# A change to a kernel

A Trainium2 kernel in raw Bass. Each change is traced through the code before it is run; then its result is given, and at the end why.

## The inputs

From the reference program:

~~~python
kernel_name = 'mk_conv_preact_d2_conv_nchw512_r2_d25f9b'
_drawn_inputs = setup_inputs
def setup_inputs(seed: int=0):
    np.random.seed(seed)
    _w = jnp.asarray
    def _rec_inputs():
        import jax
        import jax.numpy as jnp
        _gk = jax.random.key(seed)
        x = -0.0001546 + 1 * jax.random.normal(jax.random.fold_in(_gk, 1), (8, 256, 64, 64), jnp.float32)
        return x
    x = _rec_inputs()
    def _L0_conv_setup():
        import jax, jax.numpy as jnp
        import numpy as np
        WS = 8
        SHIFT = 4
        HEADS = 16
        key = jax.random.key(seed)
        k1, k2, k3 = jax.random.split(key, 3)
        x = jax.random.normal(k1, (16, 256, 64, 64), dtype=jnp.float32)
        w = jax.random.normal(k2, (HEADS, WS * WS, WS * WS), dtype=jnp.float32) * 0.02
        b = jax.random.normal(k3, (HEADS, WS * WS), dtype=jnp.float32) * 0.02
        return {'x': x, 'w': w, 'b': b}
    _L0_conv_all = _L0_conv_setup()
    _L0_conv_in = {k: v for k, v in _L0_conv_all.items() if k in ('w', 'b')}
    del _L0_conv_all
    def _L1_conv_setup():
        import jax, jax.numpy as jnp
        from jax import lax
        import numpy as np
        DIM = 8
        BN_EPS = 1e-05
        ATT_EPS = 1e-15
        key = jax.random.key(seed)
        ks = jax.random.split(key, 6)
        B, C, H, W = (2, 256, 64, 64)
        total_dim = 256
        c3 = 3 * total_dim
        x = jax.random.normal(ks[0], (B, C, H, W), dtype=jnp.float32)
        w_qkv = jax.random.normal(ks[1], (c3, C), dtype=jnp.float32) * 0.02
        w_dw = jax.random.normal(ks[2], (c3, 1, 5, 5), dtype=jnp.float32) * 0.05
        w_pw = jax.random.normal(ks[3], (c3, 8, 1, 1), dtype=jnp.float32) * 0.1
        w_proj = jax.random.normal(ks[4], (256, 2 * total_dim), dtype=jnp.float32) * 0.02
        bn_gamma = jnp.ones((256,), jnp.float32)
        bn_beta = jnp.zeros((256,), jnp.float32)
        bn_mean = jnp.zeros((256,), jnp.float32)
        bn_var = jnp.ones((256,), jnp.float32)
        return {'x': x, 'w_qkv': w_qkv, 'w_dw': w_dw, 'w_pw': w_pw, 'w_proj': w_proj, 'bn_gamma': bn_gamma, 'bn_beta': bn_beta, 'bn_mean': bn_mean, 'bn_var': bn_var}
    _L1_conv_all = _L1_conv_setup()
    _L1_conv_in = {k: v for k, v in _L1_conv_all.items() if k in ('w_qkv', 'w_dw', 'w_pw', 'w_proj', 'bn_gamma', 'bn_beta', 'bn_mean', 'bn_var')}
    del _L1_conv_all
    return {'x': x, 'L0_conv_w': _L0_conv_in['w'], 'L0_conv_b': _L0_conv_in['b'], 'L1_conv_w_qkv': _L1_conv_in['w_qkv'], 'L1_conv_w_dw': _L1_conv_in['w_dw'], 'L1_conv_w_pw': _L1_conv_in['w_pw'], 'L1_conv_w_proj': _L1_conv_in['w_proj'], 'L1_conv_bn_gamma': _L1_conv_in['bn_gamma'], 'L1_conv_bn_beta': _L1_conv_in['bn_beta'], 'L1_conv_bn_mean': _L1_conv_in['bn_mean'], 'L1_conv_bn_var': _L1_conv_in['bn_var']}
def setup_inputs(seed=0):
    import zlib
    import numpy as np
    out = dict(_drawn_inputs(seed))
    spreads = {'L1_conv_bn_gamma': (1.0, 0.6),
     'L1_conv_bn_beta': (0.0, 0.1),
     'L1_conv_bn_mean': (0.0, 0.1),
     'L1_conv_bn_var': (1.0, 0.6)}
    factors = {'L0_conv_b': 2.844,
     'L1_conv_w_qkv': 8.0,
     'L1_conv_w_dw': 8.0,
     'L1_conv_w_pw': 8.0,
     'L1_conv_w_proj': 8.0}
    for name, (base, spread) in spreads.items():
        noise = np.random.default_rng([zlib.crc32(name.encode()), seed]).standard_normal(out[name].shape)
        drawn = base * np.exp(spread * noise) if base else spread * noise
        out[name] = jnp.asarray(drawn.astype(out[name].dtype))
    for name, factor in factors.items():
        out[name] = (out[name] * factor).astype(out[name].dtype)
    return out
~~~

## The kernel

This version passes the check below. Parts that the changes do not touch are left out, as marked.

~~~python
from contextlib import ExitStack
import concourse.bass as bass
from concourse import mybir
F32 = mybir.dt.float32
F32R = mybir.dt.float32r
ALU = mybir.AluOpType
ACT = mybir.ActivationFunctionType
AX = mybir.AxisListType
P = 128
B, C, H, W = 8, 256, 64, 64
CT = C // P
GN_CH = 8
GN_EPS = 1e-5
WS, SHIFT, MIX_HEADS = 8, 4, 16
MIX_CH = C // MIX_HEADS
# ... lines 16 to 18 left out
WR = 3
GROUPS = WIN_ROWS // WR
GP = WR * PAIRS
FILLS = (GP + 1) // 2
D = 8
AH = 32
HT = P // D
QT = 6
NB = 16
# ... lines 28 to 35 left out
SQ = 32
NSQ = P // SQ
VS = SQ + 1
def at_least(eng, sem, value):
    if isinstance(value, int) and value <= 0:
        return
    eng.wait_ge(sem, value)
class Own:
    def __init__(self, eng, start):
        self.eng, self.start = eng, start
    def wait_ge(self, sem, value):
# ... lines 47 to 52 stand in the diff
        body(i, False)
    body(B // 2 - 1, True)
class Chain:
    def __init__(self, eng, sem):
        self.eng, self.sem, self.base, self.n = eng, sem, 0, 0
# ... lines 58 to 63 left out
        last = dve.bn_stats(bst[:, ct, k, :], x[:, ct, 512 * k:512 * k + 512])
# ... lines 65 to 106 left out
    sem = {n: sem_of(f"{tag}_{n}") for n in ("moments", "group_sum", "var", "std", "scale", "scaled", "chain")}
    return T, sem
def make_constants(nc, ctx, two_phases, K):
    def sb(name, shape, dt=F32):
        return ctx.enter_context(nc.sbuf_tensor(name, shape, dt))
    K["ident"] = sb("ident", [P, P])
# ... lines 113 to 131 left out
    K["w_qkv"] = two_phases.enter_context(nc.sbuf_tensor("wq_raw", [P, QT, C], F32))
# ... lines 133 to 156 left out
def window_mixing(nc, K, x_in, w_mix, b_mix, w_qkv, w_dw, x1_dram, taps_dram):
    with ExitStack() as ctx:
        def sb(name, shape, dt=F32):
            return ctx.enter_context(nc.sbuf_tensor(name, shape, dt))
        def psum(name, shape):
            return ctx.enter_context(nc.psum_tensor(name, shape, F32))
        def sem(name):
            return ctx.enter_context(nc.semaphore(name))
# ... lines 165 to 185 left out
        t_ps = psum("t_ps", [P, 3, 512])
# ... lines 187 to 198 left out
        t_full, t_taken = sem("t_full"), sem("t_taken")
        m_full, m_taken, m_taken_act = sem("m_full"), sem("m_taken"), sem("m_taken_act")
        k_full, k_taken = sem("k_full"), sem("k_taken")
# ... lines 202 to 209 left out
        block = ctx.enter_context(nc.Block())
        @block.sync
        def _(sp):
            load_matrices(sp, 0)
            sp.dma_start(b_raw[:, :], b_mix[:, :]).then_inc(b_loaded, 16)
            for t in range(QT):
                src = w_qkv.rearrange("(h k c) i -> k h c i", k=3, c=D)[t // 2, HT * (t % 2):HT * (t % 2) + HT, :, :]
                sp.dma_start(K["w_qkv"][:, t, :], src).then_inc(K["wq_loaded"], 16)
                rows = w_dw.rearrange("(h k c) i y x -> k h c (i y x)", k=3, c=D)[t // 2, HT * (t % 2):HT * (t % 2) + HT, :, :]
# ... lines 219 to 268 left out
        def _(act):
# ... lines 270 to 277 left out
            def normal_pieces(b, par):
                strips = [(0, 1, SHIFT, 16)] + [(q, q + 1, 0, 16) for q in range(1, PAIRS - 1)] + [(PAIRS - 1, PAIRS, 0, SHIFT)]
                for ct in range(CT):
                    for q0, q1, c0, c1 in strips:
                        x0 = 16 * q0 + c0 - SHIFT
                        src = x[par][:, ct, :].rearrange("p (h w) -> p h w", w=W)[:, :, x0:x0 + c1 - c0]
# ... lines 284 to 350 left out
        def _(pe):
# ... lines 352 to 363 left out
            def turn(b, g):
                for f in range(FILLS):
                    n = FILLS * g + f
                    at_least(pe, t_taken, N_T * b + n - 2)
                    for a in range(2 * f, min(2 * f + 2, GP)):
                        wy, q = WR * g + a // PAIRS, a % PAIRS
                        for ct in range(CT):
                            o = (a - 2 * f) * C + ct * P
                            last = pe.transpose(t_ps[:, n % 3, o:o + P],
                                                xpad[:, ct, q, WS * wy:WS * wy + WS, :].rearrange("p r c -> p (r c)"), K["ident"][:, :])
                    last.then_inc(t_full, 1)
# ... lines 375 to 399 left out
            def body(i, last_body):
                for par in range(2):
# ... lines 402 to 407 left out
                    rows = {3 + 2 * r: (lambda r=r: turn_back(b, 0, par, r)) for r in range(WR)}
# ... lines 409 to 420 left out
        def _(dve):
# ... lines 422 to 450 left out
            def add_bias(b, g, par, between={}):
                for hp in range(MIX_HEADS // 2):
# ... lines 453 to 462 left out
                    src = m_ps[:, n % 2, 0:2 * GP * MIX_CH].rearrange("p (h a c) -> p h a c", h=2, c=MIX_CH)
                    bb = bias[:, 2 * hp:2 * hp + 2].unsqueeze(2).unsqueeze(3).broadcast_to([P, 2, GP, MIX_CH])
                    dve.tensor_tensor(out, src, bb, ALU.add).then_inc(m_taken, 1)
            def add_row(b, g, par, r):
# ... lines 467 to 473 left out
                for u in range(3):
# ... lines 475 to 485 left out
                    last.then_inc(k_taken, 1)
# ... lines 487 to 503 left out
def projections(nc, K, x1_dram, qkv_dram, qr_dram, w_pw, bn_in, taps_dram, sorted_dram):
    with ExitStack() as ctx:
        def sb(name, shape, dt=F32):
            return ctx.enter_context(nc.sbuf_tensor(name, shape, dt))
        def psum(name, shape):
            return ctx.enter_context(nc.psum_tensor(name, shape, F32))
        def sem(name):
            return ctx.enter_context(nc.semaphore(name))
        NCH = 8
# ... lines 513 to 519 left out
        wl = sb("wql", [P, CT, QT * P], F32R)
        stage = sb("stage", [P, 4, QT, 2, PN])
# ... lines 522 to 528 stand in the diff
        mv = K["p_mv"]
        T, ns = K["p_norm"]
        o_ps = psum("o_ps", [P, 3, 512])
        t_ps = psum("pt_ps", [P, 2, 512])
        vk_ps = psum("vk_ps", [P, 2, 512])
        stat_ps = psum("pstat_ps", [P, 4])
        w_loaded, w_turned, w_split = K["wq_loaded"], sem("wq_turned"), sem("wq_split")
        zeroed = sem("zeroed")
        x_loaded = [sem(f"x1_loaded{i}") for i in range(2)]
        xn_ready, x_free = sem("pxn_ready"), sem("px_free")
# ... lines 539 to 545 stand in the diff
        stored = K["qkv_stored"]
        counted = sem("p_counted")
# ... lines 548 to 560 left out
        block = ctx.enter_context(nc.Block())
        @block.sync
        def _(sp):
            for t in range(QT):
                rows = w_pw.rearrange("(h k o) c y x -> k h o (c y x)", k=3, o=D)[t // 2, HT * (t % 2):HT * (t % 2) + HT, :, :]
                sp.dma_start(K["pw_raw"][:, t, :], rows).then_inc(K["pw_loaded"], 16)
# ... lines 567 to 570 left out
            for p in range(NPH):
                src = taps_dram.rearrange("t (h c) p n -> p c (t h) n", c=D)[p, :, :, :]
                sp.dma_start(sorted_dram[D * p:D * p + D, :, :], src).then_inc(K["taps_sorted"], 16)
# ... lines 574 to 577 left out
            def body(i, last):
                for par in range(2):
                    b = 2 * i + par
                    for n in range(NCH):
                        c = place(n)
                        p0 = 4 * ((n // 2 + 2) % 4) + 2 * ((n + 1) % 2)
                        own.wait_ge(staged, NCH * b + n + 1)
# ... lines 585 to 587 left out
                        own.wait_ge(q_ready, NCH * b + n + 1)
                        own.wait_ge(q_ready_v, NCH * b + n + 1)
# ... lines 590 to 598 left out
            at_least(eng, stored[place(n)], 16 * QT * (2 * b + uses(n)))
        def queries_copied(eng, b, n):
# ... lines 601 to 615 stand in the diff
                            last = pool.tensor_copy(inside(t, n), dense(kv[:, n % 2, j, :]))
                        last.then_inc(staged, 1)
                        pool.wait_ge(q_ready, NCH * b + n + 1)
                        pool.wait_ge(q_ready_v, NCH * b + n + 1)
                        at_least(pool, K["qr_stored"][n % 2], 32 * (4 * b + n // 2))
                        pool.tensor_tensor(tick[:, 4 + n % 4:5 + n % 4], K["ident"][:, 0:1], K["ident"][:, 1:2], ALU.add)
# ... lines 622 to 625 left out
        @block.scalar
        def _(act):
            for f in range(3):
                act.wait_ge(w_turned, f + 1)
                act.activation(wh[:, :, P * 2 * f:P * 2 * f + 2 * P], t_ps[:, f % 2, :].rearrange("p (c m) -> p c m", c=CT),
                               ACT.Copy).then_inc(w_split, 1)
                act.wait_ge(w_split, 2 * f + 2)
            def split(b, n, par):
# ... lines 634 to 637 left out
                for ct in range(CT):
                    src = x1[par][:, ct, :].rearrange("p (y py x px) -> p py px y x", py=4, x=NB, px=4)[:, py, px:px + 2, :, :]
                    last = act.activation(dense(xn[:, n % 2, ct, :]), src, ACT.Identity, bias=T["nb"][:, ct:ct + 1],
# ... lines 641 to 643 left out
                if n == NCH - 1:
                    act.activation(T["used"][:, 0:1], T["nb"][:, 0:1], ACT.Copy).then_inc(ns["scaled"], 1)
                at_least(act, o_full, QT * (NCH * b + n - 1))
                act.activation(xh[:, n % 2, :, :], xn[:, n % 2, :, :], ACT.Copy).then_inc(xh_ready, 1)
            def body(i, last_body):
                for par in range(2):
                    b = 2 * i + par
                    split(b, 0, par)
                    for n in range(NCH):
# ... lines 653 to 671 stand in the diff
                            act.wait_ge(zeroed, 3)
                        stage_free(act, b, n)
                        queries_copied(act, b, n)
                        act.activation(inside(0, n), dense(o_ps[:, 1, :]), ACT.Copy).then_inc(q_ready, 1)
# ... lines 676 to 685 left out
        @block.tensor
        def _(pe):
            pe.wait_ge(w_loaded, 16 * QT)
            for f in range(3):
                at_least(pe, w_split, 2 * (f - 1))
                for ct in range(CT):
                    for j in range(2):
                        last = pe.transpose(t_ps[:, f % 2, P * (2 * ct + j):P * (2 * ct + j) + P],
                                            w_raw[:, 2 * f + j, P * ct:P * ct + P], K["ident"][:, :])
# ... lines 695 to 732 stand in the diff
                if n == 0:
                    at_least(pe, vk_taken, 2 * b)
# ... lines 735 to 741 stand in the diff
            def body(i, last_body):
                for par in range(2):
                    b = 2 * i + par
# ... lines 745 to 757 stand in the diff
                            for link in norm_group_sums(pe, b + 1, T, mv, stat_ps, K["gavg"], ns):
                                link()
            over_image_pairs(pe, body)
        @block.vector
        def _(dve):
            chain = Chain(dve, ns["chain"])
            for f in range(3):
                dve.wait_ge(w_split, 2 * f + 1)
                hi = wh[:, :, P * 2 * f:P * 2 * f + 2 * P]
                dve.tensor_tensor(wl[:, :, P * 2 * f:P * 2 * f + 2 * P], t_ps[:, f % 2, :].rearrange("p (c m) -> p c m", c=CT),
                                  hi.bitcast(F32), ALU.subtract).then_inc(w_split, 1)
            def moments(b, par, i, quarter):
# ... lines 770 to 773 left out
                if quarter == 3:
                    dve.wait_ge(counted, 4 * b)
                    dve.tensor_copy(T["t1"][:, 0:1], K["ident"][:, 0:1])
# ... lines 777 to 780 left out
            dve.memset(stage[:, 2:4, :, :, :], 0.0).then_inc(zeroed, 1)
            dve.wait_ge(zeroed, 3)
# ... lines 783 to 786 left out
            def body(i, last_body):
                for par in range(2):
# ... lines 789 to 792 left out
                    for n in range(NCH):
                        if n + 1 < NCH:
                            split(b, n + 1)
                        if n == NCH - 1:
# ... lines 797 to 811 stand in the diff
                        dve.tensor_copy(inside(1, n), dense(o_ps[:, 2, :])).then_inc(q_ready_v, 1)
                        if nxt and 2 <= n < 6:
# ... lines 814 to 816 left out
                    dve.wait_ge(vk_full, NCH * (b + 1))
                    at = bass.ds(image(i, par), 1)
                    dve.tensor_tensor(diag[:, :, :], vk_ps[:, :, 0:SQ], K["sqmask"][:, :].unsqueeze(1).broadcast_to([P, 2, SQ]),
                                      ALU.mult).then_inc(vk_taken, 1)
                    dve.tensor_copy(K["vk"][:, 0:2, at, D:D + 1], vk_ps[:, :, SQ:VS].unsqueeze(3)).then_inc(vk_taken, 1)
                    dve.wait_ge(vk_taken, 2 * b + 1)
                    dve.tensor_reduce(K["vk"][:, 0:2, at, 0:D], diag[:, :, :].rearrange("p t (a d) -> p t d a", d=D).unsqueeze(2),
# ... lines 824 to 830 left out
def convolved_heads(nc, K, w_proj, sorted_dram, qkv_dram, yq_dram):
    with ExitStack() as ctx:
        def sb(name, shape, dt=F32):
            return ctx.enter_context(nc.sbuf_tensor(name, shape, dt))
        def psum(name, shape):
            return ctx.enter_context(nc.psum_tensor(name, shape, F32))
        def sem(name):
            return ctx.enter_context(nc.semaphore(name))
        IMG = 4
# ... lines 840 to 859 left out
        m2s = sb("m2s", [P, 2, 512])
        qy = sb("qy", [P, 2, IMG * POS])
# ... lines 862 to 868 stand in the diff
        t_ps = psum("yt_ps", [P, 2, 512])
        vk_ps = psum("yvk_ps", [P, 2, 512])
# ... lines 871 to 878 left out
        m_full, m2_out, y_made, q_out = sem("m_full"), sem("m2_out"), sem("y_made"), sem("q_out")
        kt_full, vt_full = sem("kt_full"), sem("vt_full")
        k_taken, v_taken = sem("yk_taken"), sem("yv_taken")
        vk_full, diag_ready = sem("yvk_full"), sem("diag_ready")
# ... lines 883 to 886 left out
        block = ctx.enter_context(nc.Block())
# ... lines 888 to 897 left out
        def rows(ap):
# ... lines 899 to 937 left out
        def _(act):
            act.wait_ge(pw_loaded, 16 * QT)
            act.activation(pw_rep[:, :, :, :], pw_raw[:, :, :].unsqueeze(2).broadcast_to([P, QT, NPH, D]), ACT.Copy)\
                .then_inc(pw_ready, 1)
            act.wait_ge(turned, 1)
            act.activation(pw[:, 0:4 * HT, :].rearrange("p g o -> p (g o)"), c_ps[:, 0, :], ACT.Copy).then_inc(pw_ready, 1)
            act.activation(pw[:, 4 * HT:6 * HT, :].rearrange("p g o -> p (g o)"), c_ps[:, 1, 0:2 * P], ACT.Copy)\
# ... lines 945 to 947 left out
            def weights_high(h, par):
                act.wait_ge(w_prod, 2 * (h + 1))
                at_least(act, m_full, 9 * STEPS * (h - 1))
                act.activation(wh[par][:, :, :, :], wprod[:, :, :, :], ACT.Copy).then_inc(w_hi, 1)
            def high(s, kind, slot):
# ... lines 953 to 955 left out
                act.activation(rows(dh[kind][:, DIRECT, :]), column(kind, 1), ACT.Copy).then_inc(hi_direct, 1)
                act.wait_ge(diff_ready, u + 1)
                act.activation(dh[kind][:, 0:2, :], diff[slot][:, :, :], ACT.Copy).then_inc(hi_ready, 1)
            def middle(s, kind, at, slot):
                u = 3 * s + kind
                act.wait_ge(m_full, 3 * u + 1)
                at_least(act, y_made, 2 * (u - 1))
                act.activation(m2s[:, slot, :], c_ps[:, at, :], ACT.Copy).then_inc(m2_out, 1)
# ... lines 964 to 978 stand in the diff
            high(0, 2, 0)
            def body(i, last):
                for hp, h, j, s in steps_of(i):
                    end = last and hp == 1
                    more = not (end and j == STEPS - 1)
                    first = isinstance(s, int) and s == 0
                    odd = (STEPS * hp + j) % 2
# ... lines 986 to 993 stand in the diff
                        high(s + 1, 0, 1 - odd)
                        high(s + 1, 1, odd)
# ... lines 996 to 1007 stand in the diff
            act.wait_ge(pr_turned, 2)
            act.activation(K["spread"][:, :, :].rearrange("p t c -> p (t c)"), t_ps[:, 0, :], ACT.Copy).then_inc(pr_ready, 1)
        @block.tensor
        def _(pe):
            pe.wait_ge(pw_ready, 1)
            for t in range(QT):
                dst = c_ps[:, t // 4, P * (t % 4):P * (t % 4) + P]
                last = pe.transpose(dst, pw_rep[:, t, :, :].rearrange("p a c -> p (a c)"), K["ident"][:, :])
# ... lines 1016 to 1022 stand in the diff
                        pe.wait_ge(lo_direct, u + 1)
                        at_least(pe, y_made, 2 * (u - 1))
                    elif m == 1:
                        pe.wait_ge(lo_ready, u + 1)
                        at_least(pe, m2_out, u)
                    else:
                        at_least(pe, y_made, 2 * u - 1)
                    k = 0
                    for dy in range(2):
# ... lines 1032 to 1064 stand in the diff
                for hp, h, j, s in steps_of(i):
# ... lines 1066 to 1083 stand in the diff
            pe.wait_ge(pr_scaled, 1)
            for kt in range(KT):
                for o in range(CT):
                    n0 = C * (kt % 2) + P * o
                    last = pe.transpose(c_ps[:, kt // 2, n0:n0 + P], prs[:, o, P * kt:P * kt + P], K["ident"][:, :])
            last.then_inc(pr_turned, 1)
            pe.wait_ge(pr_scaled, 3)
            for t in range(KT):
                last = pe.transpose(t_ps[:, 0, P * t:P * t + P], pick[:, t, :, :].rearrange("p a c -> p (a c)"), K["ident"][:, :])
# ... lines 1093 to 1099 left out
        @block.vector
        def _(dve):
# ... lines 1102 to 1147 left out
            def outputs(s, kind, hp, j, slot, dst):
# ... lines 1149 to 1151 left out
                dve.tensor_tensor(dst[:, 0:IMG * POS:2], c_ps[:, bank(hp, j, kind, 1), :], m2s[:, slot, :], ALU.add)\
                    .then_inc(y_made, 1)
                dve.wait_ge(m_full, 3 * u + 3)
                dve.tensor_tensor(dst[:, 1:IMG * POS:2], m2s[:, slot, :], c_ps[:, bank(hp, j, kind, 2), :], ALU.subtract)\
                    .then_inc(y_made, 1)
            def keep_diagonal(h, j, s):
                at = sums[:, bass.ds(h, 1), IMG * j:IMG * j + IMG, :]
                prod = vk_ps[:, :, 0:2 * VS].rearrange("p a (b n) -> p a b n", b=2)
                kept = diag[:, :, :]
                dve.wait_ge(vk_full, 2 * s + 2)
# ... lines 1162 to 1171 left out
            dve.memset(vT[:, :, :, :, SQ:VS], 1.0).then_inc(init, 1)
# ... lines 1173 to 1194 left out
            def body(i, last):
                for hp, h, j, s in steps_of(i):
# ... lines 1197 to 1206 left out
                        differences(s + 1, 0, 1 - odd)
                    if j == 0 and not end:
# ... lines 1209 to 1215 stand in the diff
                        low(s + 1, 0, 1 - odd)
# ... lines 1217 to 1223 stand in the diff
                        low(s + 1, 1, odd)
                        differences(s + 1, 2, 1 - odd)
# ... lines 1226 to 1238 left out
def output(nc, K, x1_dram, qr_dram, yq_dram, out_dram):
    with ExitStack() as ctx:
        def sb(name, shape, dt=F32):
            return ctx.enter_context(nc.sbuf_tensor(name, shape, dt))
        def psum(name, shape):
            return ctx.enter_context(nc.psum_tensor(name, shape, F32))
        def sem(name):
            return ctx.enter_context(nc.semaphore(name))
        UNITS, NCH = 4, 8
        HEADS = KT * HT
# ... lines 1249 to 1265 left out
        zeroed = sem("ks_zeroed")
# ... lines 1267 to 1277 left out
        block = ctx.enter_context(nc.Block())
# ... lines 1279 to 1351 left out
        def _(act):
            def high(g, c, n, tp):
                act.wait_ge(q_scaled, 4 * g + 2 * tp + c + 1)
                at_least(act, z_full, 2 * (2 * g + c - 1))
                act.activation(parity_of(qh, n, tp), parity(n, tp), ACT.Copy).then_inc(qh_ready, 1)
# ... lines 1357 to 1398 left out
        def _(pe):
# ... lines 1400 to 1424 left out
            def to_channels(g, r, tp):
# ... lines 1426 to 1429 left out
                for m, half_of in enumerate((rh, rl)):
                    for c in range(2):
                        for h in range(2):
                            rows = slice(HEADS * c + 32 * h, HEADS * c + 32 * h + 32)
# ... lines 1434 to 1480 left out
        def _(dve):
# ... lines 1482 to 1485 left out
            def tables(b, par):
                at = K["vk"][:, :, bass.ds(b, 1), :]
# ... lines 1488 to 1511 left out
            def scale(g, u, tp):
                dve.wait_ge(bc_full, 2 * g + tp + 1)
                for c in range(2):
                    at = parity(2 * u + c, tp)
# ... lines 1516 to 1534 left out
            def body(i, last_body):
                for b, par, u, g, nxt in units_of(i, last_body):
                    more = nxt or u < UNITS - 1
                    ahead = nxt or u < UNITS - 2
# ... lines 1539 to 1559 left out
        K = {}
# ... lines 1561 to 1596 left out
~~~

## The check

Each version is built for the chip and then run in the instruction-level simulator with its race detector on. The run must end, and the outputs must be finite and agree with the reference within bounds. A version can fail by a data race, a semaphore race, a deadlock, NaN or inf, wrong values, a read of memory that it has not written, or a refusal by the build. The simulator fills memory that was never written with NaN and refuses most reads of bytes that still belong to an earlier tile.

## Change 1, to the kernel above

~~~diff
--- before.py
+++ after.py
@@ -47,6 +47,12 @@
         if not isinstance(value, int):
             self.eng.wait_ge(self.start, 1)
         self.eng.wait_ge(sem, value)
+HP = P // 2
+def turn_halves(pe, ident, ps, at, block):
+    for r in range(2):
+        rows = slice(HP * r, HP * r + HP)
+        last = pe.transpose(ps[:, r, HP * at:HP * at + HP], block[rows, :], ident[rows, rows])
+    return last
 def over_image_pairs(eng, body):
     body(0, False)
     with eng.Fori(1, B // 2 - 1) as i:
@@ -522,7 +528,7 @@
         kv = sb("kv", [P, 2, 4, 512])
         qs = sb("qs", [P, 2, 2, 512])
         kT = sb("kT", [P, 2, 4, P])
-        vT = sb("vT", [P, 2, 4, NSQ, VS])
+        vT = sb("vT", [P, 2, 2, 4, NSQ // 2, VS])
         tick = sb("ptick", [P, 8])
         diag = sb("pdiag", [P, 2, SQ])
         bst = sb("pbst", [P, CT, 8, 6])
@@ -539,7 +545,7 @@
         xh_ready, xl_ready = sem("xh_ready"), sem("xl_ready")
         o_full = sem("o_full")
         kv_ready, q_ready = sem("kv_ready"), sem("q_ready")
-        kv_ready_v, q_ready_v = sem("kv_ready_v"), sem("q_ready_v")
+        q_ready_v = sem("q_ready_v")
         staged, qs_ready = sem("staged"), sem("qs_ready")
         t_full, k_turned, v_turned = sem("pt_full"), sem("k_turned"), sem("v_turned")
         vk_full, vk_taken = sem("vk_full"), sem("vk_taken")
@@ -601,15 +607,14 @@
             at_least(eng, qs_ready, NCH * b + n - (1 if n % 4 >= 2 else 5))
         @block.gpsimd
         def _(pool):
-            pool.memset(vT[:, :, :, :, SQ:VS], 1.0).then_inc(zeroed, 1)
+            pool.memset(vT[:, :, :, :, :, SQ:VS].rearrange("p u r a q c -> p (u r a q) c"), 1.0).then_inc(zeroed, 1)
             pool.memset(stage[:, 0:2, :, :, :], 0.0).then_inc(zeroed, 1)
             pool.wait_ge(zeroed, 3)
             def body(i, last_body):
                 for par in range(2):
                     b = 2 * i + par
                     for n in range(NCH):
-                        pool.wait_ge(kv_ready, 2 * (NCH * b + n + 1))
-                        pool.wait_ge(kv_ready_v, 2 * (NCH * b + n + 1))
+                        pool.wait_ge(kv_ready, 4 * (NCH * b + n + 1))
                         stage_free(pool, b, n)
                         pool.tensor_tensor(tick[:, n % 4:n % 4 + 1], K["ident"][:, 0:1], K["ident"][:, 1:2], ALU.add)
                         for j, t in enumerate((2, 4, 3, 5)):
@@ -653,19 +658,15 @@
                         if n + 1 < NCH:
                             split(b, n + 1, par)
                         o0 = QT * (NCH * b + n)
-                        def key(u):
-                            act.wait_ge(o_full, o0 + 2 * u + 1)
-                            if u == 0:
-                                at_least(act, staged, NCH * b + n - 1)
-                                at_least(act, t_full, 4 * (NCH * b + n - 1))
-                            act.activation(kv[:, n % 2, 2 * u, :], o_ps[:, (2 * u) % 3, :], ACT.Copy).then_inc(kv_ready, 1)
                         def turned(u):
-                            act.wait_ge(t_full, 4 * (NCH * b + n) + 2 * u + 1)
+                            act.wait_ge(t_full, 2 * (NCH * b + n) + u + 1)
                             at_least(act, vk_full, NCH * b + n)
-                            act.activation(kT[:, u, :, :].rearrange("p a c -> p (a c)"), t_ps[:, 0, :], ACT.Relu)\
+                            act.activation(kT[:, u, :, :].rearrange("p a (r c) -> p r a c", r=2),
+                                           t_ps[:, :, 0:4 * HP].rearrange("p r (a c) -> p r a c", a=4), ACT.Relu)\
                                 .then_inc(k_turned, 1)
-                        key(0)
-                        key(1)
+                            act.activation(vT[:, u, :, :, :, 0:SQ].rearrange("p r a q c -> p r (a q) c"),
+                                           t_ps[:, :, 4 * HP:8 * HP].rearrange("p r (a c) -> p r a c", c=SQ), ACT.Copy)\
+                                .then_inc(v_turned, 1)
                         turned(0)
                         act.wait_ge(o_full, o0 + 5)
                         if isinstance(b, int) and b == 0 and n == 0:
@@ -695,38 +696,38 @@
                 last.then_inc(w_turned, 1)
             pe.wait_ge(w_split, 6)
             pe.wait_ge(zeroed, 3)
-            def product(b, n, j):
+            def product(b, n, j, ahead=None):
                 t = TILES[j]
                 if j == 0:
-                    at_least(pe, kv_ready_v, 2 * (NCH * b + n))
-                    at_least(pe, q_ready, NCH * b + n)
+                    at_least(pe, kv_ready, 4 * (NCH * b + n))
                 if j == 1:
                     at_least(pe, q_ready, NCH * b + n)
                 if j == 2:
                     at_least(pe, q_ready_v, NCH * b + n)
                 if j == 3:
-                    pe.wait_ge(kv_ready, 2 * (NCH * b + n) + 1)
+                    pe.wait_ge(kv_ready, 4 * (NCH * b + n) + 1)
                 if j == 4:
-                    pe.wait_ge(kv_ready_v, 2 * (NCH * b + n) + 1)
+                    pe.wait_ge(kv_ready, 4 * (NCH * b + n) + 2)
                 if j == 5:
-                    pe.wait_ge(kv_ready, 2 * (NCH * b + n) + 2)
+                    pe.wait_ge(kv_ready, 4 * (NCH * b + n) + 3)
                 k = 0
                 for ct in range(CT):
                     for w, xx in ((wh, xh), (wl, xh), (wh, xl)):
+                        if k == 5 and ahead is not None:
+                            ahead()
                         last = pe.matmul(o_ps[:, j % 3, :], w[:, ct, P * t:P * t + P], xx[:, n % 2, ct, :],
                                          start=(k == 0), stop=(k == 5))
                         k += 1
                 last.then_inc(o_full, 1)
-            def turn(b, n, u):
+            def turn_ready(b, n, u):
                 at_least(pe, k_turned, 2 * (NCH * b + n) + u)
                 at_least(pe, v_turned, 2 * (NCH * b + n) + u)
-                pe.wait_ge(kv_ready, 2 * (NCH * b + n) + u + 1)
-                pe.wait_ge(kv_ready_v, 2 * (NCH * b + n) + u + 1)
+                pe.wait_ge(kv_ready, 4 * (NCH * b + n) + 2 * u + 2)
+            def turn(u, n):
                 for s in range(2):
                     for a in range(4):
-                        last = pe.transpose(t_ps[:, s, P * a:P * a + P], kv[:, n % 2, 2 * u + s, P * a:P * a + P],
-                                            K["ident"][:, :])
-                    last.then_inc(t_full, 1)
+                        last = turn_halves(pe, K["ident"], t_ps, 4 * s + a, kv[:, n % 2, 2 * u + s, P * a:P * a + P])
+                last.then_inc(t_full, 1)
             def sum_vk(b, n, u):
                 pe.wait_ge(k_turned, 2 * (NCH * b + n) + u + 1)
                 pe.wait_ge(v_turned, 2 * (NCH * b + n) + u + 1)
@@ -735,7 +736,7 @@
                 for a in range(4):
                     for q in range(NSQ):
                         ch = slice(SQ * q, SQ * q + SQ)
-                        last = pe.matmul(vk_ps[ch, u, 0:VS], kT[:, u, a, ch], vT[:, u, a, q, :],
+                        last = pe.matmul(vk_ps[ch, u, 0:VS], kT[:, u, a, ch], vT[:, u, q // 2, a, q % 2, :],
                                          start=(n == 0 and a == 0), stop=(n == NCH - 1 and a == 3))
                 if u == 1:
                     last.then_inc(vk_full, 1)
@@ -745,13 +746,14 @@
                     for n in range(NCH):
                         pe.wait_ge(xh_ready, NCH * b + n + 1)
                         pe.wait_ge(xl_ready, NCH * b + n + 1)
-                        for j in range(3):
-                            product(b, n, j)
-                        turn(b, n, 0)
+                        product(b, n, 0)
+                        product(b, n, 1)
+                        product(b, n, 2, lambda: turn_ready(b, n, 0))
+                        turn(0, n)
                         product(b, n, 3)
                         sum_vk(b, n, 0)
-                        product(b, n, 4)
-                        turn(b, n, 1)
+                        product(b, n, 4, lambda: turn_ready(b, n, 1))
+                        turn(1, n)
                         product(b, n, 5)
                         sum_vk(b, n, 1)
                         if n == 6 and not (last_body and par == 1):
@@ -797,15 +799,11 @@
                             dve.wait_ge(xn_ready, NCH * (b + 1))
                             dve.tensor_copy(T["t1"][:, 0:1], K["ident"][:, 0:1]).then_inc(x_free, 1)
                         o0 = QT * (NCH * b + n)
-                        for u in range(2):
-                            dve.wait_ge(o_full, o0 + 2 * u + 2)
-                            if u == 0:
-                                at_least(dve, staged, NCH * b + n - 1)
-                            dve.tensor_copy(kv[:, n % 2, 2 * u + 1, :], o_ps[:, (2 * u + 1) % 3, :]).then_inc(kv_ready_v, 1)
-                            dve.wait_ge(t_full, 4 * (NCH * b + n) + 2 * u + 2)
-                            at_least(dve, vk_full, NCH * b + n)
-                            dve.tensor_copy(vT[:, u, :, :, 0:SQ], t_ps[:, 1, :].rearrange("p (a q c) -> p a q c", a=4, c=SQ))\
-                                .then_inc(v_turned, 1)
+                        at_least(dve, staged, NCH * b + n - 1)
+                        at_least(dve, t_full, 2 * (NCH * b + n - 1))
+                        for j in range(4):
+                            dve.wait_ge(o_full, o0 + j + 1)
+                            dve.tensor_copy(kv[:, n % 2, j, :], o_ps[:, j % 3, :]).then_inc(kv_ready, 1)
                         dve.wait_ge(o_full, o0 + 6)
                         stage_free(dve, b, n)
                         queries_copied(dve, b, n)
@@ -862,7 +860,7 @@
         ky = sb("ky", [P, IMG * POS])
         vy = sb("vy", [P, IMG * POS])
         kT = sb("ykT", [P, 2, 4, P])
-        vT = sb("yvT", [P, 2, 4, NSQ, VS])
+        vT = sb("yvT", [P, 2, 8, NSQ // 2, VS])
         diag = sb("diag", [P, IMG, SQ])
         sums = sb("sums", [P, AH, B, D + 1])
         c_ps = psum("c_ps", [P, 4, 512])
@@ -964,15 +962,16 @@
             def relu_q(s, j):
                 act.wait_ge(y_made, 6 * s + 2)
                 act.activation(qy[:, j % 2, :], qy[:, j % 2, :], ACT.Relu).then_inc(q_out, 1)
-            def take_k(s, pair):
-                act.wait_ge(kt_full, 2 * s + pair + 1)
-                at_least(act, vk_full, 2 * (s - 1) + pair + 1)
-                act.activation(kT[:, pair, :, :].rearrange("p a c -> p (a c)"), t_ps[:, pair, :], ACT.Relu).then_inc(k_taken, 1)
-            def take_v(s, pair):
-                act.wait_ge(vt_full, 2 * s + pair + 1)
-                at_least(act, vk_full, 2 * (s - 1) + pair + 1)
-                act.activation(vT[:, pair, :, :, 0:SQ], t_ps[:, pair, :].rearrange("p (a q c) -> p a q c", a=4, c=SQ), ACT.Copy)\
-                    .then_inc(v_taken, 1)
+            def take_k(s):
+                act.wait_ge(kt_full, s + 1)
+                at_least(act, vk_full, 2 * s)
+                act.activation(kT[:, :, :, :].rearrange("p u a (r c) -> p r (u a) c", r=2),
+                               t_ps[:, :, :].rearrange("p r (a c) -> p r a c", c=HP), ACT.Relu).then_inc(k_taken, 1)
+            def take_v(s):
+                act.wait_ge(vt_full, s + 1)
+                at_least(act, vk_full, 2 * s)
+                act.activation(vT[:, :, :, :, 0:SQ].rearrange("p r a q c -> p r (a q) c"),
+                               t_ps[:, :, :].rearrange("p r (a c) -> p r a c", c=SQ), ACT.Copy).then_inc(v_taken, 1)
             high(0, 0, 0)
             weights_high(0, 0)
             high(0, 1, 1)
@@ -986,8 +985,7 @@
                     middle(s, 0, bank(hp, j, 0, 0), odd)
                     if not first:
                         high(s, 2, odd)
-                        for pair in range(2):
-                            take_v(s - 1, pair)
+                        take_v(s - 1)
                     middle(s, 1, bank(hp, j, 1, 0), 1 - odd)
                     relu_q(s, j)
                     if more:
@@ -996,12 +994,10 @@
                     middle(s, 2, bank(hp, j, 2, 0), odd)
                     if j == 0 and not end:
                         weights_high(h + 1, 1 - hp)
-                    for pair in range(2):
-                        take_k(s, pair)
+                    take_k(s)
             over_head_pairs(act, body)
             s = AH * STEPS - 1
-            for pair in range(2):
-                take_v(s, pair)
+            take_v(s)
             act.wait_ge(pr_turned, 1)
             act.activation(K["projT"][:, :, :].rearrange("p k c -> p (k c)"), c_ps[:, 0:2, :].rearrange("p a n -> p (a n)"),
                            ACT.Copy).then_inc(pr_ready, 1)
@@ -1016,7 +1012,7 @@
             last.then_inc(turned, 1)
             pe.wait_ge(pw_ready, 3)
             pe.wait_ge(init, 1)
-            def convolve(s, hp, j, kind):
+            def convolve(s, hp, j, kind, ahead=None):
                 u = 3 * s + kind
                 for m, (part, slot) in enumerate(PRODUCTS):
                     if m == 0:
@@ -1032,33 +1028,32 @@
                         o = (1 - dy) * P
                         for w, d in ((wh, dh), (wl, dh), (wh, dl)):
                             cells = d[kind][:, slot, :].rearrange("p (b n) -> p b n", b=IMG)
+                            if m == 2 and k == 5 and ahead is not None:
+                                ahead()
                             last = pe.matmul(c_ps[:, bank(hp, j, kind, m), :], w[hp][:, kind, part, o:o + P],
                                              cells[:, :, HALF * dy:HALF * dy + HALF * NB], start=(k == 0), stop=(k == 5))
                             k += 1
                     last.then_inc(m_full, 1)
-            def turn(s, src, kind, pair, taken, before, full):
-                pe.wait_ge(y_made, 2 * (3 * s + kind) + 2)
-                at_least(pe, taken, before)
-                for a in range(4):
-                    o = 512 * pair + P * a
-                    last = pe.transpose(t_ps[:, pair, P * a:P * a + P], src[:, o:o + P], K["ident"][:, :])
+            def k_ready(s):
+                pe.wait_ge(y_made, 2 * (3 * s + 1) + 2)
+                at_least(pe, v_taken, s)
+            def v_ready(s):
+                pe.wait_ge(y_made, 2 * (3 * s + 2) + 2)
+                pe.wait_ge(k_taken, s + 1)
+            def turn(src, full):
+                for a in range(8):
+                    last = turn_halves(pe, K["ident"], t_ps, a, src[:, P * a:P * a + P])
                 last.then_inc(full, 1)
-            def turn_k(s):
-                for pair in range(2):
-                    turn(s, ky, 1, pair, v_taken, 2 * (s - 1) + pair + 1, kt_full)
-            def turn_v(s):
-                for pair in range(2):
-                    turn(s, vy, 2, pair, k_taken, 2 * s + pair + 1, vt_full)
             def sum_vk(s, pair):
-                pe.wait_ge(k_taken, 2 * s + pair + 1)
-                pe.wait_ge(v_taken, 2 * s + pair + 1)
+                pe.wait_ge(k_taken, s + 1)
+                pe.wait_ge(v_taken, s + 1)
                 at_least(pe, diag_ready, 2 * s)
                 for b in range(2):
                     for half in range(2):
                         a = 2 * b + half
                         for q in range(NSQ):
                             ch = slice(SQ * q, SQ * q + SQ)
-                            last = pe.matmul(vk_ps[ch, pair, VS * b:VS * b + VS], kT[:, pair, a, ch], vT[:, pair, a, q, :],
+                            last = pe.matmul(vk_ps[ch, pair, VS * b:VS * b + VS], kT[:, pair, a, ch], vT[:, q // 2, 4 * pair + a, q % 2, :],
                                              start=(half == 0), stop=(half == 1))
                 last.then_inc(vk_full, 1)
             def body(i, last):
@@ -1066,18 +1061,19 @@
                     prev = not isinstance(s, int) or s >= 1
                     if j == 0:
                         pe.wait_ge(w_lo, h + 1)
-                    convolve(s, hp, j, 0)
+                    convolve(s, hp, j, 0, (lambda: v_ready(s - 1)) if prev else None)
                     if prev:
-                        turn_v(s - 1)
+                        turn(vy, vt_full)
                     convolve(s, hp, j, 1)
                     if prev:
                         for pair in range(2):
                             sum_vk(s - 1, pair)
-                    convolve(s, hp, j, 2)
-                    turn_k(s)
+                    convolve(s, hp, j, 2, lambda: k_ready(s))
+                    turn(ky, kt_full)
             over_head_pairs(pe, body)
             s = AH * STEPS - 1
-            turn_v(s)
+            v_ready(s)
+            turn(vy, vt_full)
             for pair in range(2):
                 sum_vk(s, pair)
             pe.wait_ge(y_made, 6 * s + 6)
@@ -1209,7 +1205,7 @@
                         weights(h + 1)
                     if j == STEPS - 1 and not end:
                         weights_low(h + 1, 1 - hp)
-                    at_least(dve, kt_full, 2 * s)
+                    at_least(dve, kt_full, s)
                     outputs(s, 1, hp, j, 1 - odd, ky)
                     if more:
                         low_direct(s + 1, 0)
@@ -1217,7 +1213,7 @@
                         differences(s + 1, 1, odd)
                     if not isinstance(s, int) or s >= 1:
                         keep_diagonal(h if j else h - 1, (j - 1) % STEPS, s - 1)
-                    at_least(dve, vt_full, 2 * s)
+                    at_least(dve, vt_full, s)
                     outputs(s, 2, hp, j, odd, vy)
                     if more:
                         low_direct(s + 1, 1)
~~~

### Trace

1. Hunks in order.
   - New `HP = 64` and `turn_halves`: two 64-row transposes, half r into bank r of `ps`.
   - Projections: `vT` becomes [P,2,2,4,2,33]; `kv_ready_v` is removed; the memset view and the pool wait change.
   - ACT loses `key`, and `turned` now drains both kT and vT.
   - PE: `product` waits, the `ahead` hook, `turn_ready`/`turn`, `sum_vk` indexing, body order.
   - DVE: makes all four kv copies.
   - Heads: `vT` becomes [P,2,8,2,33]; `take_k`/`take_v` handle both pairs at once; `convolve` gets `ahead`; `turn` covers 8 blocks; `kt_full`/`vt_full`/`k_taken`/`v_taken` now count one per step; two DVE waits are rescaled.

2. Is the half transpose legal and correct? `pe.transpose(ps[:, r, HP*at:HP*at+HP], block[rows, :], ident[rows, rows])` has input [64,128] and identity [64,64], both starting at partition 0 or 64, and output [128,64]. `ident[64:128, 64:128]` is the diagonal block, hence an identity. Row halves are different row tiles. The Trainium skill's PSUM page says that two row tiles writing one bank x quadrant at once collide. Here r=0 always goes to bank 0 and r=1 to bank 1, at every call site. The full-height matmuls of `product`, `sum_vk` and `convolve` around them write `o_ps`, `vk_ps` or `c_ps`, which are other banks. The collision does not arise.

3. One increment sits on the last r=1 transpose. The TensorE page of the Trainium skill states that matmuls complete in program order, tiles included, so `t_full` covers all 16 transposes.

4. Projections layout. `turn(u,n)`: s=0 uses at=0..3 (columns 0..255), s=1 uses at=4..7 (columns 256..511); the last slice is 448:512, within the bank. kT: input [P,2,4,64]; output `p r a c` of [P,4,128] is [P,2,4,64], so element (r,a,c) goes to channel 64r+c of block a. vT: 256 columns as 8x32, index 2a+q'; the output merges (a q) with strides 66 and 33, which merges cleanly, giving [P,2,8,32]. `sum_vk` reads `vT[:, u, q//2, a, q%2, :]`: q=3 gives r=1, q'=1, channels 96..127, matching kT's `ch`. Each operand has three free dims. The ones memset merges (u r a q) with strides 528, 264, 66, 33, giving 32 columns of one element. All 33 columns are therefore written.

5. ACT writes vT before its own `zeroed` wait at n=0. Could that meet the pool memset? The bytes differ (0:32 against 32:33), and PE waits `zeroed` 3 before any turn, while ACT waits `t_full`. The order exists anyway.

6. Counts for kv, with N = NCH*b+n. DVE adds 4 per chunk, alone on `kv_ready`. N=0: copies follow `o_full` 1,2,3,4. For N=2, kv slot 0 is reused: `staged >= 1` means the pool finished chunk 0; `t_full >= 2` means both turns of chunk 0 ended. For N=63: staged 62, t_full 124, the same relation. The pool waits `4*(N+1)`, all four copies. The index mapping j=0..3 to kv 0..3 matches the former u/odd mapping.

7. `o_ps` banks. Product 0 (bank 0) follows chunk N-1's j=3 copy: `kv_ready 4N`. Product 1 (bank 1) waits `q_ready N`, the ACT read of j=4. Product 2 (bank 2) waits `q_ready_v N`. Products 3, 4, 5 wait 4N+1, 4N+2, 4N+3, the copies of j=0,1,2. Does removing `q_ready` from j=0 expose anything? Bank 0 is never read by the query copies, so no.

8. `t_ps` reuse. Turn 0 waits `k_turned`/`v_turned` at 2N, turn 1 at 2N+1, and ACT increments both once per `turned`. ACT waits `t_full 2N+u+1`. Overwriting kT/vT waits `vk_full N`, meaning chunk N-1's sums are finished. The startup weight transposes are drained by `w_split 6`.

9. Can the early waits inside products lock? At product 2, `kv_ready 4N+2` needs only products 0 and 1. At product 4, `4N+4` needs products 2 and 3, and `k_turned 2N+1` needs `turned(0)`, which ACT runs before `act.wait_ge(o_full, o0 + 5)`. Product 4's missing increment is thus not needed by its own wait. DVE's loop waits only up to o0+4 before its sixth-product wait. ACT's `split(b,n+1)` waits `o_full 6N`, already reached. No cycle. The position of `turned(1)` is among omitted lines 676-685; the printed lines show nothing that contradicts it.

10. Removed DVE waits on `t_full` and `vk_full` guarded `t_ps` and vT only; both accesses moved to ACT, which has both waits. The image-end DVE read still waits `vk_full NCH*(b+1)`.

11. Heads layout. `turn` runs a=0..7 and fills 512 columns in each of two banks. `take_k`: t_ps as [P,2,8,64]; kT `(u a)` strides 512 and 128 merge to 8. `take_v`: [P,2,16,32] on both sides, strides 66 and 33. `sum_vk` reads block `4*pair+a`, half `q//2`. The five-index memset still fits [P,2,8,2,33]. The vT total of 528 floats is unchanged.

12. Heads counts, step s. PE inside convolve(s,0): `v_ready(s-1)` is `y_made 6s`, `k_taken s`. Both come from step s-1, whose convolutions and key turn are already issued. Then the value turn gives `vt_full s`; `take_v(s-1)` waits exactly s, and `vk_full 2(s-1)`. `sum_vk(s-1)` waits both taken at s, raising `vk_full` to 2s. Inside convolve(s,2): `k_ready(s)` is `y_made 6s+4`, `v_taken s`. The first needs outputs(s,1), fed by convolve(s,1) and `middle(s,1)`; ACT passes `take_v(s-1)` before that. `take_k(s)` waits `kt_full s+1`, `vk_full 2s`. s=0: prev is false, `v_taken 0` is skipped, kt_full 1. s=1: y_made 6, k_taken 1. The last step ends with `v_ready(s)`, turn and sums, matched by the final `take_v(s)`.

13. Source reuse: outputs(s,1) overwrites ky after `kt_full s`, the turn of s-1; outputs(s,2) overwrites vy after `vt_full s`. DVE's outputs(s,1) depends on no increment held back by convolve(s,2). `keep_diagonal(s-1)` needs `vk_full 2s`, raised before convolve(s,2). No circular wait. The final `pick` transposes into t_ps follow `sum_vk`'s `v_taken s+1`, so ACT has drained those banks.

14. Weighing: layouts, bank ownership and every rescaled count agree. The riskiest new access is the pair of row-tiled transposes, closed by `ps[:, r, ...]` giving each row tile its own bank. The remaining doubt is omitted lines using a changed name and the builder's treatment of half-height transposes. The forecast is a pass.

Verdict before the run: it passes the check (chance of passing: 88 in 100).

### Result

The version passed the check. It also gave the right result on a Trainium2 chip.

## Why change 1 passed

A near version failed with a data race:

~~~text
PsumBankConflict: PSUM bank conflict (core 0): Activation READ(pt_ps) and the earlier DVE READ(pt_ps) both use PSUM bank 3, partitions 0-31, and nothing orders them: the earlier instruction is DVE instruction #729 and engine Activation is only synchronized with DVE instructions through #728.
Prior Instruction I-14394 : DVE TensorCopy wait:S[pt_full]>=1 out=[dt.float32@vT_set:[[1056, 128], [132, 4], [33, 2], [1, 32]]] in=[dt.float32@pt_ps_set+256:[[1024, 128], [1, 256]]] 
[cut]
~~~

From that version to this one (the hunks that bear on the fault; 13 others are left out):

~~~diff
--- before.py
+++ after.py
@@ -660,10 +659,4 @@
                             split(b, n + 1, par)
                         o0 = QT * (NCH * b + n)
-                        def key(u):
-                            act.wait_ge(o_full, o0 + 2 * u + 1)
-                            if u == 0:
-                                at_least(act, staged, NCH * b + n - 1)
-                                at_least(act, t_full, 2 * (NCH * b + n - 1))
-                            act.activation(kv[:, n % 2, 2 * u, :], o_ps[:, (2 * u) % 3, :], ACT.Copy).then_inc(kv_ready, 1)
                         def turned(u):
                             act.wait_ge(t_full, 2 * (NCH * b + n) + u + 1)
@@ -672,6 +665,7 @@
                                            t_ps[:, :, 0:4 * HP].rearrange("p r (a c) -> p r a c", a=4), ACT.Relu)\
                                 .then_inc(k_turned, 1)
-                        key(0)
-                        key(1)
+                            act.activation(vT[:, u, :, :, :, 0:SQ].rearrange("p r a q c -> p r (a q) c"),
+                                           t_ps[:, :, 4 * HP:8 * HP].rearrange("p r (a c) -> p r a c", c=SQ), ACT.Copy)\
+                                .then_inc(v_turned, 1)
                         turned(0)
                         act.wait_ge(o_full, o0 + 5)
@@ -713,21 +706,23 @@
                     at_least(pe, q_ready_v, NCH * b + n)
                 if j == 3:
-                    pe.wait_ge(kv_ready, 2 * (NCH * b + n) + 1)
+                    pe.wait_ge(kv_ready, 4 * (NCH * b + n) + 1)
                 if j == 4:
-                    pe.wait_ge(kv_ready_v, 2 * (NCH * b + n) + 1)
+                    pe.wait_ge(kv_ready, 4 * (NCH * b + n) + 2)
                 if j == 5:
-                    pe.wait_ge(kv_ready, 2 * (NCH * b + n) + 2)
+                    pe.wait_ge(kv_ready, 4 * (NCH * b + n) + 3)
                 k = 0
                 for ct in range(CT):
                     for w, xx in ((wh, xh), (wl, xh), (wh, xl)):
+                        if k == 5 and ahead is not None:
+                            ahead()
                         last = pe.matmul(o_ps[:, j % 3, :], w[:, ct, P * t:P * t + P], xx[:, n % 2, ct, :],
                                          start=(k == 0), stop=(k == 5))
                         k += 1
                 last.then_inc(o_full, 1)
-            def turn(b, n, u):
+            def turn_ready(b, n, u):
                 at_least(pe, k_turned, 2 * (NCH * b + n) + u)
                 at_least(pe, v_turned, 2 * (NCH * b + n) + u)
-                pe.wait_ge(kv_ready, 2 * (NCH * b + n) + u + 1)
-                pe.wait_ge(kv_ready_v, 2 * (NCH * b + n) + u + 1)
+                pe.wait_ge(kv_ready, 4 * (NCH * b + n) + 2 * u + 2)
+            def turn(u, n):
                 for s in range(2):
                     for a in range(4):
@@ -804,15 +800,9 @@
                             dve.tensor_copy(T["t1"][:, 0:1], K["ident"][:, 0:1]).then_inc(x_free, 1)
                         o0 = QT * (NCH * b + n)
-                        for u in range(2):
-                            dve.wait_ge(o_full, o0 + 2 * u + 2)
-                            if u == 0:
-                                at_least(dve, staged, NCH * b + n - 1)
-                            dve.tensor_copy(kv[:, n % 2, 2 * u + 1, :], o_ps[:, (2 * u + 1) % 3, :]).then_inc(kv_ready_v, 1)
-                            dve.wait_ge(t_full, 2 * (NCH * b + n) + u + 1)
-                            at_least(dve, vk_full, NCH * b + n)
-                            for r in range(2):
-                                last = dve.tensor_copy(vT[:, u, :, 2 * r:2 * r + 2, 0:SQ],
-                                                       t_ps[:, r, 4 * HP:8 * HP].rearrange("p (a q c) -> p a q c", a=4, c=SQ))
-                            last.then_inc(v_turned, 1)
+                        at_least(dve, staged, NCH * b + n - 1)
+                        at_least(dve, t_full, 2 * (NCH * b + n - 1))
+                        for j in range(4):
+                            dve.wait_ge(o_full, o0 + j + 1)
+                            dve.tensor_copy(kv[:, n % 2, j, :], o_ps[:, j % 3, :]).then_inc(kv_ready, 1)
                         dve.wait_ge(o_full, o0 + 6)
                         stage_free(dve, b, n)
~~~

The half transposes changed what each PSUM bank holds. In the kernel before the change, keys filled `t_ps[:, 0, :]` for Activation and values filled `t_ps[:, 1, :]` for DVE, so the two readers had separate banks. `turn_halves` writes to `ps[:, r, ...]`, which suits the two row tiles. Each bank then holds key columns 0 to 255 and value columns 256 to 511.

The near version kept the value drain on DVE, `t_ps[:, r, 4 * HP:8 * HP]`, beside Activation's key drain over both banks. Both engines waited for the same `t_full` and `vk_full` counts, and neither waited for the other's drain. The message shows that pair: a DVE TensorCopy from `pt_ps_set+256`, width 256, and an Activation read of the same bank 3, with no order between them. Disjoint columns do not help. The rule is in the message and in the Trainium skill's PSUM page: two engines must not access one bank and quadrant at once, reads against reads included.

Here both drains are in Activation's `turned`: the `kT` activation, then the `vT` activation ending in `.then_inc(v_turned, 1)`. DVE no longer reads `t_ps` in the chunk loop. Before PE refills the banks, `turn_ready` waits for both `k_turned` and `v_turned`. The convolved heads likewise drain both kinds through `take_k` and `take_v` on Activation.

The trace in hindsight. The forecast was right. Step 10 holds the deciding fact, "both accesses moved to ACT", but no step asks whether two engines may read the shared banks; step 2 tests only PE's two row tiles. Step 4, "Each operand has three free dims": the two drains have three, the `sum_vk` operand `vT[:, u, q // 2, a, q % 2, :]` has one, and the memset view has two. Step 11, "The vT total of 528 floats": it is 2 x 8 x 2 x 33 = 1056 per partition before and after. Step 9's "already reached" is not shown: the printed Activation waits for chunk N-1 stop at `o0 + 5`, so Activation may still have to wait for product 5. That wait cannot lock, because product 5 needs nothing from Activation beyond `turned(0)`. The place of `turned(1)` was left out; step 13 rested partly on left-out lines of `outputs`. The result settles the doubts about half-height transposes and changed names in omitted lines.

To carry over. When a change repacks a PSUM tile so that one bank holds data for two consumers, list every engine that reads each bank and check that one engine does all the reads or a semaphore orders them, even for disjoint columns.
